# A change to a kernel

A Trainium2 kernel in raw Bass. Each change is traced through the code before it is run; then its result is given, and at the end why.

## The inputs

From the reference program:

~~~python
kernel_name = 'mk_adaln_d2_jaxref_r8_059e0f'
~~~

The reference program's inputs, by name, type and shape:

~~~text
L0_attn_x: float32 [1, 2048, 128]
L0_attn_norm_g: float32 [128]
L0_attn_norm_b: float32 [128]
L0_attn_qw: float32 [128, 128]
L0_attn_kw: float32 [128, 128]
L0_attn_vw: float32 [128, 128]
L0_attn_ow: float32 [128, 128]
L0_attn_ob: float32 [128]
L0_attn_ffn_norm_g: float32 [128]
L0_attn_ffn_norm_b: float32 [128]
L0_attn_w1: float32 [256, 128]
L0_attn_b1: float32 [256]
L0_attn_w2: float32 [128, 256]
L0_attn_b2: float32 [128]
L0_ffn_w_router: float32 [128, 8]
L0_ffn_w1: float32 [8, 128, 512]
L0_ffn_b1: float32 [8, 512]
L0_ffn_w2: float32 [8, 512, 128]
L0_ffn_b2: float32 [8, 128]
L0_c: float32 [1, 128]
L0_wmod: float32 [128, 768]
L1_attn_W_in: float32 [512, 128]
L1_attn_conv_w: float32 [256, 1, 4]
L1_attn_conv_b: float32 [256]
L1_attn_A_log: float32 [256, 16]
L1_attn_W_dt: float32 [256, 64]
L1_attn_b_dt: float32 [256]
L1_attn_W_B: float32 [16, 128]
L1_attn_W_C: float32 [16, 128]
L1_attn_W_out: float32 [128, 256]
L1_ffn_w_freq_real: float32 [128, 128]
L1_ffn_w_freq_imag: float32 [128, 128]
L1_ffn_bias: float32 [128]
L1_c: float32 [1, 128]
L1_wmod: float32 [128, 768]
~~~

## The kernel

This version passes the check below. Parts that the changes do not touch are left out, as marked.

~~~python
from contextlib import ExitStack
import numpy as np
import concourse.bass as bass
from concourse import mybir
ALU = mybir.AluOpType
ACT = mybir.ActivationFunctionType
AX = mybir.AxisListType
F32 = mybir.dt.float32
F32R = mybir.dt.float32r
BF16 = mybir.dt.bfloat16
P = 128
T = 2048
D = 128
TC = 512
NC = T // TC
NJ = TC // P
HEADS = 16
DH = D // HEADS
E = 8
HID = 512
NK = HID // P
NG = 6
NS = 16
DI = 256
ND = DI // P
# ... lines 26 to 29 left out
NR = DH // 2
# ... lines 31 to 33 left out
WIDTHS = [512, 512, 512, 512]
NL = len(WIDTHS)
ALONE = (NL * E - AHEAD) // 2 * 2
TOT = (ALONE + NP - 1) // NP * NP
COLS = ["norm_g", "norm_b", "ob", "ffn_g", "ffn_b", "b1_0", "b1_1", "b2", "conv_b0", "conv_b1",
        "b_dt0", "b_dt1", "c0", "c1", "gamma"]
COL = {n: i for i, n in enumerate(COLS)}
def build(nc, a, out):
    ctx = ExitStack()
    with ctx:
# ... lines 44 to 49 left out
        cols = sb("cols", [P, len(COLS)])
        ident = sb("ident", [P, P])
# ... lines 52 to 64 left out
        a_neg = sb("a_neg", [P, ND, NS])
        w_fft = sb("w_fft", [P, P])
        bias_row = sb("bias_row", [P, P])
        mods = sb("mods", [P, 8])
        gates = sb("gates", [P, 4, P])
# ... lines 70 to 76 left out
        wts = sb("wts", [P, NL, P])
# ... lines 78 to 81 left out
        ones = sbe("ones", [P, 8])
        group_avg = sbe("group_avg", [P, P])
        dft = sbe("dft", [P, 3, P])
# ... lines 85 to 88 left out
        w_o = sbe("w_o", [P, P])
        w_f1 = sbe("w_f1", [P, 2, P])
        w_f2 = sbe("w_f2", [P, 2, P])
        w_freq = sbe("w_freq", [P, 2, P])
        g_freq = sbe("g_freq", [P, 2, P])
        silu_c = sbe("silu_c", [P, 2])
        silu_cb = sbe("silu_cb", [P, 2, P])
# ... lines 96 to 112 left out
        nrm = sbe("nrm", [P, 2 * NJ])
        rnm = sbe("rnm", [P, 2 * NJ])
        x3T = sbe("x3T", [P, 2, TC])
        S = sbe("S", [P, DH, TC])
        q2 = sbe("q2", [P, 2, TC])
        rb = sbe("rb", [P, 4, TC])
        w_mod = S[:, 0:3, :].rearrange("p a b -> p (a b)").rearrange("p (l n) -> p l n", l=2)
        Qsb = sbe("Qsb", [P, 4, TC])
        ln0_x = Qsb[:, :, :].rearrange("p a (j d) -> p (a j) d", d=D)
        ZA = sbe("ZA", [P, 2, TC])
# ... lines 123 to 154 left out
        pO, pY0, pY1, pB = (ps(n) for n in ("pO", "pY0", "pY1", "pB"))
        pH01 = ctx.enter_context(nc.psum_tensor("pH01", [P, 2, TC], F32))
        pH0, pH1 = pH = [pH01[:, 0, :], pH01[:, 1, :]]
        pCT = ctx.enter_context(nc.psum_tensor("pCT", [P, 2, TC], F32))
        pC, pQ = pCT[:, 0, :], pCT[:, 1, :]
        pY = [pY0, pY1]
        PS = pH + pY
        pT = pH1
# ... lines 163 to 178 left out
        def tail_bank(c):
            return [(stage_bank(p, at)) for p, stages in later_stages() for at, stage, q, *_ in stages
                    if stage == "project" and q == c][0]
        def totals(p):
            return p + 1 - TOT
        def summed(c):
            return NP * (c + 1) <= TOT
        def sums(p):
# ... lines 187 to 198 stand in the diff
            mam_st mam_cd mam_bB mam_ub mam_dA mam_sc mam_z mam_zs  mam_y mam_y2 mam_o mam_x
            fft_o fft_b fft_x vec_chain act_chain pool_chain out_done""".split()
        s = {n: sem(n) for n in names}
# ... lines 202 to 208 stand in the diff
            def inner(p):
                c, k = divmod(p, NP)
                tail, front = c - 1, c + 1
                plan = []
                if 0 <= tail:
                    plan += [(1, "mid", "gate", tail), (2, "A", "project", tail), (2, "end", "tail_x", tail),
# ... lines 215 to 226 left out
                return [stage for when, *stage in plan if when == k]
# ... lines 228 to 231 left out
            last = NL - 1
            for stage in (("A", "total", NL * NP - 1), ("end", "gate", last), ("A", "project", last), ("end", "tail_x", last),
                          ("end", "bias", last), ("mid", "ln_last", last), ("A", "fill", 4),
                          ("A", "ln_turn", last, 2), ("A", "fill", 1), ("A", "fft", last)):
                yield (NL * NP, [stage])
        turns = [(0, 0)] + [(k[0], c) for _, stages in later_stages() for at, stage, c, *k in stages if stage == "ln_turn"]
# ... lines 238 to 249 stand in the diff
            sp.dma_start(w_f2[:, :, :], a["w_f2"]).then_inc(s["ld_ffn"], 16)
            sp.dma_start(w_router[:, :], a["w_router"]).then_inc(s["ld_moe"], 16)
            sp.dma_start(w_e1[:, :, :], a["w_e1"]).then_inc(s["ld_moe"], 16)
            sp.dma_start(w_e2[:, :, :], a["w_e2"]).then_inc(s["ld_moe"], 16)
            sp.dma_start(b_e1[:, :], a["b_e1"]).then_inc(s["ld_moe"], 16)
            sp.dma_start(b_e2[:, :, :], a["b_e2"]).then_inc(s["ld_moe"], 16)
            for n, t in (("w_in", w_in), ("w_dt", w_dt), ("w_bc", w_bc), ("w_out", w_out), ("a_log", a_neg),
                         ("w_freq", w_freq), ("conv_row", w_cx), ("part_row", part_row), ("later", later), ("dft", dft)):
                src = a[n].to_broadcast([P, ND, TAPS, P]) if n == "conv_row" else a[n]
                sp.dma_start(t[:], src).then_inc(s["ld_mam"], 16)
            ov = out.rearrange("(b p) d -> p b d", p=P)
            def store(c):
                sp.wait_ge(s["fft_x"], c + 1)
                sp.dma_start(rows_of(ov, c), outb[:, 0:blocks(c), :]).then_inc(s["out_done"], 16)
            for c in range(NL):
                w = WIDTHS[c]
                sp.wait_ge(s["mam_bcs"], c + 1)
                sp.dma_start(c_rows[c][:, 0:w], BCf[NS:2 * NS, c % 2, 0:w]).then_inc(s["mam_cd"], 16)
                sp.wait_ge(s["mam_cd"], 16 * (c + 1))
                for k in range(NP):
                    p = NP * c + k
                    if p >= NCB:
                        sp.wait_ge(s["mam_z"], 2 * (p - NCB + 1))
                    rows = c_rows[c:c + 1, 2 * k:2 * k + 2, 0:w].to_broadcast([P, 2, w])
                    q = p % NCB
                    sp.dma_start(Crow[:, 2 * q:2 * q + 2, 0:w], rows).then_inc(mam_c[q], 16)
# ... lines 276 to 278 left out
            sp.wait_ge(s["out_done"], 16 * NL)
        @block.gpsimd
        def _(pool):
            chain = [0]
            def link(ins):
                ins.then_inc(s["pool_chain"], 1)
                chain[0] += 1
                pool.wait_ge(s["pool_chain"], chain[0])
# ... lines 287 to 306 left out
            def output(p, o):
                m, w = 2 * p + o, WIDTHS[p // NP]
                c, k = divmod(p, NP)
                part = slice(2 * o, 2 * o + 2)
# ... lines 311 to 324 left out
                pool.tensor_tensor(Z, Hs[:, 2 * o:2 * o + 2, 0:w],
                                   Crow[:, 2 * (p % NCB) + o:2 * (p % NCB) + o + 1, 0:w].to_broadcast([P, ND, w]),
                                   ALU.mult).then_inc(s["mam_z"], 1)
                done["mam_z"] = m + 1
            def add_up(p):
# ... lines 330 to 336 left out
                pool.dma_start(Acc[:, c % 2, :, 0:w], [Zev, ZS][p % 2][:, :, 0:w], accum_op=ALU.add).then_inc(mam_s[p % 2], 16)
            link(pool.memset(mhalf[:, :], -0.5))
            pool.memset(ones[:, :], 1.0).then_inc(s["set_pool"], 1)
            for c in range(NC):
                jj = slice(c * NJ, (c + 1) * NJ)
                pool.wait_ge(s["ln_stats"], c + 1)
                link(pool.tensor_scalar(ln0_ve[:, jj], ln0_mv[:, jj, 1], EPS, None, ALU.add))
# ... lines 344 to 346 left out
            def expert_weights(q):
                if q == 0:
                    pool.wait_ge(s["ld_moe"], 16 * NMO)
                    pool.wait_ge(s["set_dve"], 3)
                gb = gates[:, 1:2, :]
                part = slice(E * NK // NC * q, E * NK // NC * (q + 1))
                pool.tensor_tensor(w_e2[:, part, :], w_e2[:, part, :], gb.to_broadcast([P, E * NK // NC, P]),
                                   ALU.mult).then_inc(s["set_pool"], 1)
                part = slice(E // NC * q, E // NC * (q + 1))
                pool.wait_ge(s["w_hi"], q + 1)
                pool.tensor_tensor(w_e1l[:, part, :], w_e1[:, part, :], w_e1h[:, part, :].bitcast(F32),
                                   ALU.subtract).then_inc(s["set_pool"], 1)
                if q == 0:
                    pool.tensor_tensor(b_e2[:, :, :], b_e2[:, :, :], gb.to_broadcast([P, NJ, P]),
                                       ALU.mult).then_inc(s["set_pool"], 1)
            pool.wait_ge(s["ld_mam"], 16 * NMA)
            pool.tensor_copy(sel[:, :], part_row[:, :]).then_inc(s["set_pool"], 1)
            for d in range(ND):
                pool.tensor_tensor(w_cx[:, d, :, :], w_cx[:, d, :, :], w_in[:, d:d + 1, :].to_broadcast([P, TAPS, P]),
                                   ALU.mult).then_inc(s["conv_w"], 1)
# ... lines 367 to 372 stand in the diff
                        pool.wait_ge(s["att_zs"], R)
                    pool.tensor_tensor(ZA[:, :, :], Qsb[:, 2 * (R % 2):2 * (R % 2) + 2, :], S[:, 2 * r:2 * r + 2, :],
                                       ALU.mult).then_inc(s["att_zo"], 1)
                    pool.wait_ge(s["att_zo"], R + 1)
                    if R >= 2:
                        pool.wait_ge(s["att_ow"], R - 1)
                    pool.tensor_tensor(ZAs[:, R % 2, :], ZA[:, 0, :], ZA[:, 1, :], ALU.add).then_inc(s["att_zs"], 1)
# ... lines 380 to 385 left out
            pool.tensor_tensor(w_out[:, :, :], w_out[:, :, :], gates[:, 2:3, :].to_broadcast([P, ND, P]),
                               ALU.mult).then_inc(s["set_pool"], 1)
            ln(0)
            def bias(c):
# ... lines 390 to 393 left out
                pool.tensor_tensor(outb[:, 0:J, :], rows_of(X, c), bias_row[:, None, :].to_broadcast([P, J, D]),
                                   ALU.add).then_inc(s["fft_b"], 1)
# ... lines 396 to 402 left out
            def rows(c):
# ... lines 404 to 410 left out
                link(pool.tensor_copy(st, bc))
                link(pool.tensor_tensor(st[32:64, :], bc[32:64, :], st[32:64, :], ALU.subtract))
                link(pool.tensor_tensor(P1[64:96, 0:w], bc[64:96, :], st[64:96, :], ALU.subtract))
# ... lines 414 to 416 left out
            def gate(c):
# ... lines 418 to 424 left out
                pool.tensor_tensor(Acc[:, c % 2, 0:2, 0:w], Acc[:, c % 2, 0:2, 0:w], Acc[:, c % 2, 2:4, 0:w],
                                   ALU.add).then_inc(s["mam_zs"], 1)
                pool.wait_ge(s["mam_zs"], c + 1)
                done["mam_zs"] = c + 1
                for d in range(ND):
                    pool.tensor_tensor(y2[:, d, 0:w], Acc[:, c % 2, d, 0:w], half_of(gz, c)[:, d, :],
                                       ALU.mult).then_inc(s["mam_y2"], 1)
# ... lines 432 to 445 left out
        def _(vec):
            chain = [0]
            L = [0]
            def link(ins):
                ins.then_inc(s["vec_chain"], 1)
                chain[0] += 1
                vec.wait_ge(s["vec_chain"], chain[0])
# ... lines 453 to 455 left out
            def ln_stats(c):
# ... lines 457 to 461 left out
                link(ins)
# ... lines 463 to 465 left out
            def ln_last(c):
# ... lines 467 to 469 left out
                for j in range(blocks(c)):
                    ins = vec.tensor_scalar(ln_x[:, j, :], rows_of(X, c)[:, j, :], ln_mv[:, j, 0:1], ln_rs[:, j:j + 1],
                                            ALU.subtract, ALU.mult)
                ins.then_inc(s["ln_xn"], 1)
            def gn(g, gamma, beta):
                link(vec.bn_aggr(gn_mv[:, :], gn_st[:, :, :].rearrange("p c k -> p (c k)")))
                vec.tensor_copy(gn_me[:, 0:1], gn_mv[:, 0:1])
                vec.scalar_tensor_tensor(gn_me[:, 1:2], gn_mv[:, 0:1], gn_mv[:, 0:1], gn_mv[:, 1:2],
                                         ALU.mult, ALU.add).then_inc(s["gn_m"], 1)
                vec.wait_ge(s["gn_mm"], g + 1)
                link(vec.tensor_copy(gn_g[:, :], pO[:, 0:2]))
                link(vec.scalar_tensor_tensor(gn_ve[:, :], gn_g[:, 0:1], gn_g[:, 0:1], gn_g[:, 1:2],
                                              ALU.mult, ALU.subtract))
                vec.tensor_scalar(gn_ve[:, :], gn_ve[:, :], -1.0, EPS, ALU.mult, ALU.add).then_inc(s["gn_v"], 1)
                vec.wait_ge(s["gn_r"], g + 1)
                link(vec.tensor_tensor(gn_sb[:, 0:1], gn_rs[:, :], col(gamma), ALU.mult))
                link(vec.scalar_tensor_tensor(gn_sb[:, 1:2], gn_g[:, 0:1], gn_sb[:, 0:1], col(beta),
                                              ALU.mult, ALU.subtract))
                vec.tensor_scalar(gn_sb[:, 1:2], gn_sb[:, 1:2], -1.0, None, ALU.mult).then_inc(s["gn_ready"], 1)
            def ln0_stats(c):
                vec.wait_ge(ld_x[c], 16)
                for j in range(c * NJ, (c + 1) * NJ):
                    ins = vec.bn_stats(ln0_st[:, j, :], X[:, j, :])
                link(ins)
                for j in range(c * NJ, (c + 1) * NJ):
                    ins = vec.bn_aggr(ln0_mv[:, j, :], ln0_st[:, j, :])
                ins.then_inc(s["ln_stats"], 1)
            def modulation(l):
                vec.wait_ge(s["mod_mm"], 2 * l + 2)
                vec.tensor_copy(mods[:, 4 * l:4 * l + 4], [pT, pB][l][:, 0:4])
# ... lines 500 to 562 stand in the diff
                    if c:
                        vec.wait_ge(s["att_zo"], R - NR + 1)
                    for o in range(2):
                        i = 2 * r + o
                        vec.wait_ge(s["att_kb"], 2 * R + o + 1)
                        sig(vec.tensor_tensor(pH[o][:, :], pH[o][:, :], vp[:, :], ALU.mult), "att_u", 2 * R + o + 1)
# ... lines 569 to 589 stand in the diff
                sig(vec.tensor_tensor(Xc, Xc, j4([pB, pC][c % 2][:, :]), ALU.add), "ffn_x1", c + 1)
            for c in range(NC):
                vec.wait_ge(s["ffn_o"], c + 1)
                if c >= 2:
                    vec.wait_ge(s["ffn_tok"], c - 1)
                vec.scalar_tensor_tensor(x3T[:, c % 2, :], pY[c % 2][:, :], col("b2"), hT[:, c, :], ALU.add,
                                         ALU.add).then_inc(s["ffn_x3"], 1)
# ... lines 597 to 601 left out
            def route(c, b):
# ... lines 603 to 606 left out
                def over(v):
                    return v[:, :, None].to_broadcast([P, J, E])
                link(vec.tensor_reduce(mx, logits, AX.X, ALU.max))
                vec.tensor_tensor(lg[:, 0:J, :], logits, over(mx), ALU.subtract).then_inc(s["moe_lg"], 1)
                vec.wait_ge(s["moe_ex"], c + 1)
                link(vec.tensor_reduce(sm, ex[:, 0:J, :], AX.X, ALU.add))
                link(vec.reciprocal(rs, sm))
                link(vec.tensor_tensor(pr[:, 0:J, :], ex[:, 0:J, :], over(rs), ALU.mult))
                full = [P, J, E, E]
                G, M = cmp_[:, 0, 0:J, :, :], cmp_[:, 1, 0:J, :, :]
                link(vec.tensor_tensor(G, pr[:, 0:J, None, :].to_broadcast(full), pr[:, 0:J, :, None].to_broadcast(full), ALU.is_gt))
                link(vec.tensor_tensor(M, G, later[:, None, :, 0:E].to_broadcast(full), ALU.mult))
                link(vec.tensor_tensor(G, M, M.rearrange("p t i j -> p t j i"), ALU.subtract))
                link(vec.tensor_reduce(rank[:, 0:J, :], G, AX.X, ALU.add))
                link(vec.tensor_tensor(rank[:, 0:J, :], rank[:, 0:J, :], later[:, None, :, E].to_broadcast([P, J, E]), ALU.is_lt))
                sig(vec.tensor_tensor(wts[:, c, 0:J * E].rearrange("p (t e) -> p t e", e=E), rank[:, 0:J, :], pr[:, 0:J, :],
                                      ALU.mult), "moe_w", c + 1)
            def weigh(c, b):
                vec.wait_ge(s["moe_bias"], c + 1)
                Xc = rows_of(X, c)
                sig(vec.tensor_tensor(Xc, Xc, tokens(PS[b], c), ALU.add), "moe_xb", c + 1)
            def moe_acc(g):
                c, e = divmod(g, E)
                vec.wait_ge(s["moe_g2"], NK * (g + 1))
                for j in range(blocks(c)):
                    Xj = rows_of(X, c)[:, j, :]
                    ins = vec.scalar_tensor_tensor(Xj, pO[:, j * P:(j + 1) * P], wts[:, c, j * E + e:j * E + e + 1], Xj,
# ... lines 634 to 640 left out
            def products(m):
# ... lines 642 to 644 left out
                vec.tensor_tensor(pU[:, :, 0:w], half_of(u, c), pB[:, None, 0:w].to_broadcast([P, ND, w]),
                                  ALU.mult).then_inc(s["mam_ub"], 1)
            def scans(m):
# ... lines 648 to 654 left out
                for d in range(ND):
                    vec.tensor_tensor_scan(Hs[:, 2 * o + d, 0:w], dA[:, 4 * (p % 2) + 2 * o + d, 0:w], pU[:, d, 0:w],
                                           HL[:, d, n:n + 1] if c else 0.0, ALU.mult, ALU.add).then_inc(s["mam_sc"], 1)
# ... lines 658 to 660 left out
            def gate(c):
# ... lines 662 to 664 left out
                for d in range(ND):
                    vec.tensor_tensor(y2[:, d, 0:WIDTHS[c]], pY[d][:, 0:WIDTHS[c]], half_of(gz, c)[:, d, :], ALU.mult).then_inc(s["mam_y2"], 1)
            def tail_x(c):
                vec.wait_ge(s["mam_o"], c + 1)
                Xc = rows_of(X, c)
                sig(vec.tensor_tensor(Xc, Xc, tokens(PS[tail_bank(c)], c), ALU.add), "mam_x", c + 1)
            def fft(c, b):
# ... lines 672 to 674 left out
                sig(vec.tensor_tensor(ob, tokens(PS[b], c), ob, ALU.add), "fft_x", c + 1)
            vec.memset(h3T[:, 0:HALO], 0.0).then_inc(s["mam_hist"], 1)
            def run(p, stages, last):
                for at, stage, c, *k in stages:
# ... lines 679 to 681 left out
                    if stage in ("ln_stats", "ln_last", "step", "gate", "tail_x"):
                        {"ln_stats": ln_stats, "ln_last": ln_last, "step": step, "gate": gate, "tail_x": tail_x}[stage](c)
                    elif stage in ("route", "weigh", "fft"):
                        {"route": route, "weigh": weigh, "fft": fft}[stage](c, b)
# ... lines 686 to 698 left out
        @block.scalar
        def _(act):
            chain = [0]
            L = [0]
            def link(ins):
# ... lines 704 to 714 stand in the diff
                w = WIDTHS[c]
                if high is not None:
                    act.wait_ge(s["h2_lo"], c)
                    act.wait_ge(s["moe_rt"], c)
                    nc.scalar.activation(high, PS[b][:, 0:w], ACT.Identity, bias=mods[:, m:m + 1],
# ... lines 720 to 723 left out
            act.wait_ge(s["set_dve"], 1)
# ... lines 725 to 728 left out
            L[0] = NC
            def xn_of(k, c):
                act.wait_ge(s["gn_ready"], k + 1)
                if c >= 2:
                    act.wait_ge(s["att_qkv" if k == 0 else "ffn_h"], (3 if k == 0 else 2) * (c - 1))
# ... lines 734 to 759 stand in the diff
                    act.wait_ge(s["att_qb"], R + 1)
# ... lines 761 to 768 stand in the diff
                    act.wait_ge(s["ld_moe"], 16 * NMO)
                part = slice(E // NC * c, E // NC * (c + 1))
                nc.scalar.copy(w_e1h[:, part, :], w_e1[:, part, :]).then_inc(s["w_hi"], 1)
            act.wait_ge(s["ld_mam"], 16 * NMA)
            nc.scalar.activation(a_neg[:, :, :], a_neg[:, :, :], ACT.Exp).then_inc(s["exp_A"], 1)
            act.wait_ge(s["set_dve"], 3)
            xn_of(1, 0)
            for c in range(NC):
                if c + 1 < NC:
                    xn_of(1, c + 1)
                for m in range(2):
# ... lines 780 to 782 left out
                    nc.scalar.activation(h1[:, 2 * (c % 2) + m, :], pH[m][:, :], ACT.Silu,
# ... lines 784 to 789 left out
            def turn(c, b):
                act.wait_ge(s["moe_wt"], c + 1)
                nc.scalar.copy(wT[:, :], PS[b][:, P:2 * P]).then_inc(s["moe_wts"], 1)
            def x_part(c, d, b):
# ... lines 794 to 798 left out
                if d and c + 1 < NL:
                    nc.scalar.copy(h3T[:, 0:HALO], h3T[:, w:w + HALO]).then_inc(s["mam_hist"], 1)
            def rows(c, b):
# ... lines 802 to 805 left out
                nc.scalar.copy(BCf[:, c % 2, 0:w], PS[b][0:96, 0:w]).then_inc(s["mam_bcs"], 1)
# ... lines 807 to 825 left out
            def decays(p):
# ... lines 827 to 831 left out
                for r in range(4):
                    n = 2 * k + r // 2
                    nc.scalar.activation(dA[:, 4 * (p % 2) + r, 0:WIDTHS[c]], half_of(dt, c)[:, r % 2, :], ACT.Exp,
                                         scale=a_neg[:, r % 2, n:n + 1]).then_inc(s["mam_dA"], 1)
            def turned(c, which, b):
                ln([h2T, h4T, h4T][which][:, 0:WIDTHS[c]], c, 2 + 2 * which, b, None if which else h2h[:, c, 0:WIDTHS[c]])
            def run(p, stages, places):
                for at, stage, c, *k in stages:
                    if at not in places:
                        continue
                    if stage in ("ln_turn", "route", "turn", "x_part", "rows", "dt_part", "z_part"):
                        {"ln_turn": turned, "route": route, "turn": turn, "x_part": x_part, "rows": rows, "dt_part": dt_part,
                         "z_part": z_part}[stage](c, *k, stage_bank(p, at))
# ... lines 845 to 855 left out
        def _(pe):
            mm = nc.tensor.matmul
# ... lines 858 to 863 left out
            def ln(c, b):
                use(b, "ln_evac", L[0] + 1)
                pe.wait_ge(s["ln_xn"], L[0] + 1)
                for j in range(blocks(c)):
                    ins = nc.tensor.transpose(PS[b][:, j * P:(j + 1) * P], ln_x[:, j, :], ident[:, :])
                ins.then_inc(s["ln_tr"], 1)
                L[0] += 1
# ... lines 871 to 879 stand in the diff
                    mm([pT, pB][l][:, i:i + 1], wm(k), silu_c[:, l:l + 1], start=True, stop=True)
# ... lines 881 to 889 stand in the diff
                for j in range(NJ):
                    ins = nc.tensor.transpose(pCT[:, c % 2, j * P:(j + 1) * P], ln0_x[:, c * NJ + j, :], ident[:, :])
                ins.then_inc(s["ln_tr"], 1)
            L[0] = NC
            def warm(bank, n):
# ... lines 895 to 932 stand in the diff
            def out_part(R):
# ... lines 934 to 939 stand in the diff
                if R >= NR * NC:
# ... lines 941 to 978 stand in the diff
            def ffn_tok(c):
                pe.wait_ge(s["ffn_x3"], c + 1)
                if c >= 2:
                    pe.wait_ge(s["ffn_x1"], c - 1)
                for j in range(NJ):
                    ins = mm([pB, pC][c % 2][:, j * P:(j + 1) * P], x3T[:, c % 2, j * P:(j + 1) * P], diag_ga[:, :],
                             start=True, stop=True)
                ins.then_inc(s["ffn_tok"], 1)
            for c in range(NC):
                pe.wait_ge(s["xn_ready"], NC + c + 1)
# ... lines 989 to 999 stand in the diff
                        pe.wait_ge(s["ffn_x3"], c - 1)
                    ins = mm(pY[c % 2][:, :], w_f2[:, m, :], h1[:, 2 * (c % 2) + m, :], start=(m == 0), stop=(m == 1))
                ins.then_inc(s["ffn_o"], 1)
            ln(0, 1)
            ffn_tok(NC - 1)
            def route(c, b):
                pe.wait_ge(s["ln_evac"], E0[c])
                if c == 0:
                    pe.wait_ge(s["ld_moe"], 16 * NMO)
                h = h2T[:, :]
                use(b, "moe_lg", c + 1)
                for j in range(blocks(c)):
                    ins = mm(PS[b][:, j * E:(j + 1) * E], h[:, j * P:(j + 1) * P], w_router[:, :], start=True, stop=True)
                ins.then_inc(s["moe_rt"], 1)
            def turn(c, b):
                pe.wait_ge(s["moe_w"], c + 1)
                use(b, "moe_wts", c + 1)
                nc.tensor.transpose(PS[b][:, P:2 * P], wts[:, c, :], ident[:, :]).then_inc(s["moe_wt"], 1)
            def weigh(c, b):
                pe.wait_ge(s["moe_wts"], c + 1)
                use(b, "moe_xb", c + 1)
                for j in range(blocks(c)):
                    ins = mm(PS[b][:, j * P:(j + 1) * P], wT[:, :], b_e2[:, j, :], start=True, stop=True)
                ins.then_inc(s["moe_bias"], 1)
            def up(g, k):
                n = NK * g + k
                use(n % 2, "moe_g", n + 1)
                c, part, w = g // E, slice(k * P, (k + 1) * P), WIDTHS[g // E]
# ... lines 1028 to 1031 left out
                mm(pH[n % 2][:, 0:w], w_e1h[:, g % E, part], h2h[:, c, 0:w], start=True, stop=False)
                mm(pH[n % 2][:, 0:w], w_e1h[:, g % E, part], h2l[:, c, 0:w], start=False, stop=False)
                mm(pH[n % 2][:, 0:w], w_e1l[:, g % E, part], h2h[:, c, 0:w], start=False, stop=True).then_inc(s["moe_h"], 1)
# ... lines 1035 to 1084 left out
            def x_part(c, d, b):
# ... lines 1086 to 1091 left out
                for k in range(TAPS):
                    ins = mm(PS[b][:, 0:w], w_cx[:, d, k, :], h3T[:, k:k + w], start=(k == 0), stop=(k == TAPS - 1))
                ins.then_inc(s["mam_xp"], 1)
            def rows(c, b):
                pe.wait_ge(s["ln_evac"], E1[c])
                use(b, "mam_bcs", c + 1)
                mm(PS[b][0:96, 0:WIDTHS[c]], w_bc[:, :], h4T[:, 0:WIDTHS[c]], start=True, stop=True).then_inc(s["mam_bc"], 1)
            def dt_part(c, d, b):
                pe.wait_ge(s["ln_evac"], E1[c])
                use(b, "mam_dt", 2 * c + d + 1)
                mm(PS[b][:, 0:WIDTHS[c]], w_dt[:, d, :], h4T[:, 0:WIDTHS[c]], start=True, stop=True).then_inc(s["mam_dtp"], 1)
            def z_part(c, d, b):
                use(b, "mam_gz", 2 * c + d + 1)
                mm(PS[b][:, 0:WIDTHS[c]], w_in[:, ND + d, :], h4T[:, 0:WIDTHS[c]], start=True, stop=True).then_inc(s["mam_zp"], 1)
            def row_b(m):
# ... lines 1107 to 1109 left out
                    pe.wait_ge(s["mam_st"], c + 1)
                if m:
                    pe.wait_ge(s["mam_ub"], m)
                mm(pB[:, 0:w], sel[:, n:n + 1].to_broadcast([96, P]), ST[:, c % 2, 0:w], start=True, stop=True).then_inc(s["mam_bB"], 1)
            def total(p, o):
                if not 0 <= p < NL * NP or not alone(p):
# ... lines 1116 to 1122 stand in the diff
                    use(3, "mam_y", 1)
                Z = [Zev, ZS][p % 2]
                pe.wait_ge(s["mam_z"], 2 * p + o + 1)
                for d in range(ND):
                    ins = mm(pY[d][:, 0:w], ident[:, :], Z[:, 2 * o + d, 0:w], start=(k == 0 and o == 0),
                             stop=(k == NP - 1 and o == 1))
                if o:
                    ins.then_inc(s["mam_y"], 1)
            def fill(n):
                pe.wait_ge(s[held[2][0]], held[2][1])
                warm(pY0, n)
# ... lines 1134 to 1136 left out
            def project(c, b):
# ... lines 1138 to 1141 left out
                for j in range(blocks(c)):
                    for d in range(ND):
                        ins = mm(PS[b][:, j * P:(j + 1) * P], y2[:, d, j * P:(j + 1) * P], w_out[:, d, :],
                                 start=(d == 0), stop=(d == 1))
                ins.then_inc(s["mam_o"], 1)
            def fft(c, b):
                use(b, "fft_x", c + 1)
                pe.wait_ge(s["ln_evac"], E2[c])
                for j in range(blocks(c)):
                    ins = mm(PS[b][:, j * P:(j + 1) * P], h4T[:, j * P:(j + 1) * P], w_fft[:, :], start=True, stop=True)
# ... lines 1152 to 1155 left out
            def run(p, stages, places):
                for at, stage, *k in stages:
                    if at in places and stage in mine:
                        mine[stage](*k, stage_bank(p, at))
            for p, stages in later_stages():
                pair(p, stages)
def constants():
    n = np.arange(D)
    turn = 2 * np.pi * (np.outer(n, n) % D) / D
    dft = np.stack([np.cos(turn), np.sin(turn), -np.sin(turn)], 1).astype(np.float32)
# ... lines 1166 to 1173 left out
def kernel(**inputs):
# ... lines 1175 to 1183 left out
    cols = {
# ... lines 1185 to 1222 left out
~~~

## The check

Each version is built for the chip and then run in the instruction-level simulator with its race detector on. The run must end, and the outputs must be finite and agree with the reference within bounds. A version can fail by a data race, a semaphore race, a deadlock, NaN or inf, wrong values, a read of memory that it has not written, or a refusal by the build. The simulator fills memory that was never written with NaN and refuses most reads of bytes that still belong to an earlier tile. The race detector takes semaphore waits and drains, with what follows from them, as order. Queue order serves between TensorE's matmuls and transposes, except in the row-tile case below; on another engine it does not order a compute instruction's write after an earlier compute instruction's read, whatever the distance. It also counts as data races, when nothing orders them, two engines on one PSUM bank and 32-partition quadrant, reads included; two matmuls from different row tiles of one tiling mode into one bank and quadrant; and two Pool instructions in which different Q7 cores both read or both write the same 16 partitions, the cores being counted from each operand's start partition. A wait on an engine's compute instruction covers its earlier compute instructions. Most reads of SBUF or PSUM bytes last written under another tensor's name are refused, padding included.

## Change 1, to the kernel above

~~~diff
--- before.py
+++ after.py
@@ -187,12 +187,12 @@
             return len([q for q in range(min(p + 1, TOT)) if q % 2 == p % 2 and q % NP])
         def col(n):
             return cols[:, COL[n]:COL[n] + 1]
-        names = """ld_small ld_attn ld_ffn ld_moe ld_mam
+        names = """ld_cols ld_ident ld_mod0 ld_mod1 ld_small ld_attn ld_ffn ld_moe ld_mam
             silu_c_ready mod_mm set_cb set_dve set_pool w_hi h2_hi h2_lo fr_mm fr_sb fft_mm fft_w exp_A neg_A
             ln_stats ln_rstd ln_xn ln_tr ln_evac conv_w
             gn_m gn_mm gn_v gn_r gn_ready xn_ready
             att_pick att_qkv att_sq att_hi att_lo att_ss att_nr att_r att_rb att_rbs att_vp
-            att_kb att_qb att_qs att_u att_sc att_zo att_zs att_ow att_x2
+            att_kb att_qb att_qs att_u att_sc att_zo att_zs att_zl att_ow att_x2
             ffn_h ffn_silu ffn_o ffn_x3 ffn_tok ffn_x1
             moe_rt moe_lg moe_ex moe_w moe_wt moe_wts moe_bias moe_xb moe_h moe_g moe_g2 moe_acc
             mam_hist mam_xp mam_zp mam_gz mam_dtp mam_bc mam_bcs mam_xc mam_dt mam_u
@@ -202,7 +202,7 @@
         ld_x = [sem(f"ld_x{c}") for c in range(NC)]
         mam_c = [sem(f"mam_c{i}") for i in range(NCB)]
         mam_s = [sem(f"mam_s{i}") for i in range(2)]
-        NSM, NAT, NFF, NMO, NMA = 6, 2, 2, 5, 10
+        NSM, NAT, NFF, NMO, NMA = 2, 2, 2, 5, 10
         c_rows = nc.dram_tensor("c_rows", (NL, NS, TC), F32).ap()
         block = ctx.enter_context(nc.Block())
         def later_stages():
@@ -238,12 +238,12 @@
         E0, E1, E2 = ({c: NC + i + 1 for i, (which, c) in enumerate(turns) if which == n} for n in range(3))
         @block.sync
         def _(sp):
-            sp.dma_start(cols[:, :], a["cols"]).then_inc(s["ld_small"], 16)
+            sp.dma_start(cols[:, :], a["cols"]).then_inc(s["ld_cols"], 16)
             xv = a["x"].rearrange("(c j p) d -> c p j d", c=NC, j=NJ)
             for c in range(NC):
                 sp.dma_start(X[:, c * NJ:(c + 1) * NJ, :], xv[c]).then_inc(ld_x[c], 16)
                 if c == 0:
-                    sp.dma_start(ident[:, :], a["ident"]).then_inc(s["ld_small"], 16)
+                    sp.dma_start(ident[:, :], a["ident"]).then_inc(s["ld_ident"], 16)
             sp.dma_start(w_qkv[:, :, :], a["w_qkv"]).then_inc(s["ld_attn"], 16)
             sp.dma_start(w_o[:, :], a["w_o"]).then_inc(s["ld_attn"], 16)
             sp.dma_start(w_f1[:, :, :], a["w_f1"]).then_inc(s["ld_ffn"], 16)
@@ -367,6 +367,8 @@
             for c in range(NC):
                 for r in range(NR):
                     R = NR * c + r
+                    if R == NR * NC - 1:
+                        break
                     pool.wait_ge(s["att_qs"], R + 1)
                     pool.wait_ge(s["att_sc"], 2 * R + 2)
                     if R:
@@ -500,63 +502,71 @@
                 link(vec.tensor_copy(gates[:, 2 * l:2 * l + 2, :], [pO, pY0][l][:, 0:256].rearrange("p (g d) -> p g d", g=2)))
                 mc = mods[:, 4 * l:4 * l + 4].rearrange("p (a b) -> p a b", b=2)[:, :, 1]
                 vec.tensor_scalar(mc, mc, 1.0, None, ALU.add).then_inc(s["set_dve"], 1)
-            def clamp_gates():
+            def gate_sizes():
                 link(vec.tensor_scalar(gate_t[:, :, :], gates[:, :, :], 0.0, 2.0, ALU.is_ge, ALU.mult))
                 link(vec.scalar_tensor_tensor(gates[:, :, :], gates[:, :, :], -1.0, gates[:, :, :], ALU.mult, ALU.max))
                 link(vec.tensor_scalar(gates[:, :, :], gates[:, :, :], 0.25, None, ALU.max))
+            def gate_signs():
                 link(vec.scalar_tensor_tensor(gates[:, :, :], gate_t[:, :, :], -1.0, gates[:, :, :], ALU.add, ALU.mult))
                 vec.tensor_tensor(diag_ga[:, :], ident[:, :], gates[:, 0, :], ALU.mult)
                 vec.tensor_tensor(bias_row[:, :], bias_row[:, :], gates[:, 3, :], ALU.mult).then_inc(s["set_dve"], 1)
-            ln0_stats(0)
-            vec.wait_ge(s["silu_c_ready"], 1)
-            vec.tensor_copy(silu_cb[:, 0, :], silu_c[:, 0:1].to_broadcast([P, P])).then_inc(s["set_cb"], 1)
-            vec.tensor_copy(silu_cb[:, 1, :], silu_c[:, 1:2].to_broadcast([P, P])).then_inc(s["set_cb"], 1)
-            for c in range(1, NC):
-                ln0_stats(c)
-            modulation(0)
-            for c in range(NC):
+            def ln0_apply(c):
                 vec.wait_ge(s["ln_rstd"], c + 1)
                 vec.wait_ge(s["ln_stats"], c + 1)
                 for j in range(c * NJ, (c + 1) * NJ):
                     ins = vec.tensor_scalar(ln0_x[:, j, :], X[:, j, :], ln0_mv[:, j, 0:1], ln0_rs[:, j:j + 1],
                                             ALU.subtract, ALU.mult)
                 ins.then_inc(s["ln_xn"], 1)
+            vec.wait_ge(s["silu_c_ready"], 1)
+            vec.tensor_copy(silu_cb[:, 0, :], silu_c[:, 0:1].to_broadcast([P, P])).then_inc(s["set_cb"], 1)
+            vec.tensor_copy(silu_cb[:, 1, :], silu_c[:, 1:2].to_broadcast([P, P])).then_inc(s["set_cb"], 1)
+            ln0_stats(0)
+            ln0_apply(0)
+            ln0_stats(1)
+            modulation(0)
+            ln0_stats(2)
+            ln0_stats(3)
+            for c in range(1, NC):
+                ln0_apply(c)
             L[0] = NC
-            modulation(1)
             for c in range(NC):
                 vec.wait_ge(s["ln_evac"], c + 1)
                 ins = vec.bn_stats(gn_st[:, c, :], hT[:, c, :])
             link(ins)
             gn(0, "norm_g", "norm_b")
+            modulation(1)
             def qk_parts(c):
-                for k in range(2):
-                    vec.wait_ge(s["att_hi"], 2 * c + k + 1)
-                    vec.wait_ge(s["att_sq"], 2 * c + k + 1)
+                for i, k in enumerate((1, 0)):
+                    vec.wait_ge(s["att_hi"], 2 * c + i + 1)
                     vec.tensor_tensor(qk_lo[:, 2 * (c % 2) + k, :], pY[k][:, :], qk_hi[:, 2 * (c % 2) + k, :].bitcast(F32),
                                       ALU.subtract).then_inc(s["att_lo"], 1)
-            def norms(c):
-                vec.wait_ge(s["att_nr"], c + 1)
-                link(vec.tensor_scalar(nrm[:, :], nrm[:, :], 1e-12, None, ALU.max))
-                vec.reciprocal(rnm[:, :], nrm[:, :]).then_inc(s["att_r"], 1)
+            def norms(c, i=None):
+                part = slice(0, 2 * NJ) if i is None else slice(NJ * i, NJ * i + NJ)
+                vec.wait_ge(s["att_nr"], 2 * c + (2 if i is None else i + 1))
+                n = nrm[:, part]
+                link(vec.scalar_tensor_tensor(n, n, 1e-12, n, ALU.max, ALU.max))
+                vec.reciprocal(rnm[:, part], n).then_inc(s["att_r"], 1)
             def values(c):
                 vec.wait_ge(s["att_qkv"], 3 * c + 3)
-                vec.wait_ge(s["att_rbs"], 2 * c + 2)
+                vec.wait_ge(s["att_rbs"], 2 * c + 1)
                 sig(vec.tensor_tensor(vp[:, :], pB[:, :], rb[:, 2 * (c % 2) + 1, :], ALU.mult), "att_vp", c + 1)
             def finish(c):
                 vec.wait_ge(s["att_ow"], NR * (c + 1))
+                vec.wait_ge(s["att_rbs"], 2 * c + 2)
                 link(vec.scalar_tensor_tensor(pO[:, :], pO[:, :], float(1.0 / np.sqrt(DH)), rb[:, 2 * (c % 2), :],
                                               ALU.mult, ALU.mult))
                 sig(vec.scalar_tensor_tensor(hT[:, c, :], pO[:, :], col("ob"), hT[:, c, :], ALU.add, ALU.add),
                     "att_x2", c + 1)
                 link(vec.bn_stats(gn_st[:, c, :], hT[:, c, :]))
-            vec.memset(wts[:, :, :], 0.0)
             vec.tensor_copy(pick[:, :, :].rearrange("p i (h v) -> p i h v", v=DH),
                             ident[:, :].rearrange("p (h i) -> p i h", i=DH)[:, :, :, None].to_broadcast([P, DH, HEADS, DH])
                             ).then_inc(s["att_pick"], 1)
+            gate_sizes()
             qk_parts(0)
-            clamp_gates()
-            norms(0)
+            norms(0, 0)
+            gate_signs()
             values(0)
+            norms(0, 1)
             for c in range(NC):
                 for r in range(NR):
                     R = NR * c + r
@@ -569,21 +579,28 @@
                         sig(vec.tensor_tensor_scan(S[:, i, :], col("gamma").to_broadcast([P, TC]), pH[o][:, :],
                                                    S[:, i, TC - 1:TC] if c else 0.0, ALU.mult, ALU.add),
                             "att_sc", 2 * R + o + 1)
+                        if r == 1 and o == 0 and c + 1 < NC:
+                            qk_parts(c + 1)
                         if r == 2 and o == 0 and c:
                             finish(c - 1)
-                    if c + 1 < NC and r < NR - 1:
-                        [qk_parts, norms, lambda c: None][r](c + 1)
+                        if r == 3 and o == 0 and c + 1 < NC:
+                            norms(c + 1)
                 if c + 1 < NC:
                     values(c + 1)
-            vec.wait_ge(s["fr_mm"], 2)
-            vec.tensor_copy(g_freq[:, 0, :], pH0[:, 0:P]).then_inc(s["fr_sb"], 1)
-            vec.tensor_copy(g_freq[:, 1, :], pH1[:, 0:P]).then_inc(s["fr_sb"], 1)
+            vec.wait_ge(s["att_qs"], NR * NC)
+            vec.wait_ge(s["att_zs"], NR * NC - 1)
+            vec.tensor_tensor(ZA[:, :, :], Qsb[:, 2:4, :], S[:, DH - 2:DH, :], ALU.mult).then_inc(s["att_zl"], 1)
             finish(NC - 1)
             gn(1, "ffn_g", "ffn_b")
+            vec.wait_ge(s["fr_mm"], 2)
+            vec.tensor_copy(g_freq[:, 0, :], pQ[:, 0:P]).then_inc(s["fr_sb"], 1)
+            vec.tensor_copy(g_freq[:, 1, :], pQ[:, P:2 * P]).then_inc(s["fr_sb"], 1)
+            vec.wait_ge(s["exp_A"], 1)
+            vec.scalar_tensor_tensor(a_neg[:, :, :], a_neg[:, :, :], -2.0, a_neg[:, :, :], ALU.mult,
+                                     ALU.add).then_inc(s["neg_A"], 1)
+            vec.memset(wts[:, :, :], 0.0)
             vec.wait_ge(s["fft_mm"], 1)
-            vec.scalar_tensor_tensor(w_fft[:, :], pH0[:, 0:P], 1.0 / D, gates[:, 3, :], ALU.mult, ALU.mult).then_inc(s["fft_w"], 1)
-            vec.wait_ge(s["exp_A"], 1)
-            vec.tensor_scalar(a_neg[:, :, :], a_neg[:, :, :], -1.0, None, ALU.mult).then_inc(s["neg_A"], 1)
+            vec.scalar_tensor_tensor(w_fft[:, :], pQ[:, 2 * P:3 * P], 1.0 / D, gates[:, 3, :], ALU.mult, ALU.mult).then_inc(s["fft_w"], 1)
             def ffn_x1(c):
                 vec.wait_ge(s["ffn_tok"], c + 1)
                 Xc = X[:, c * NJ:(c + 1) * NJ, :]
@@ -704,11 +721,11 @@
                 ins.then_inc(s["act_chain"], 1)
                 chain[0] += 1
                 act.wait_ge(s["act_chain"], chain[0])
-            act.dma_start(w_mod[:, 0, :], a["w_mod0"]).then_inc(s["ld_small"], 16)
+            act.dma_start(w_mod[:, 0, :], a["w_mod0"]).then_inc(s["ld_mod0"], 16)
             act.dma_start(group_avg[:, :], a["group_avg"]).then_inc(s["ld_small"], 16)
             act.dma_start(bias_row[:, :], a["fft_bias"].to_broadcast([P, P])).then_inc(s["ld_small"], 16)
-            act.dma_start(w_mod[:, 1, :], a["w_mod1"]).then_inc(s["ld_small"], 16)
-            act.wait_ge(s["ld_small"], 16 * NSM)
+            act.dma_start(w_mod[:, 1, :], a["w_mod1"]).then_inc(s["ld_mod1"], 16)
+            act.wait_ge(s["ld_cols"], 16)
             nc.scalar.activation(silu_c[:, :], cols[:, COL["c0"]:COL["c0"] + 2], ACT.Silu).then_inc(s["silu_c_ready"], 1)
             def ln(dest, c, m, b, high=None):
                 act.wait_ge(s["ln_tr"], L[0] + 1)
@@ -734,26 +751,28 @@
                 nc.scalar.activation(xn[:, c % 2, :], hT[:, c, :], ACT.Identity, bias=gn_sb[:, 1:2],
                                      scale=gn_sb[:, 0:1]).then_inc(s["xn_ready"], 1)
             def qk_parts(c):
-                for k in range(2):
-                    act.wait_ge(s["att_qkv"], 3 * c + k + 1)
+                for i, k in enumerate((1, 0)):
+                    act.wait_ge(s["att_qkv"], 3 * c + i + 1)
                     if c >= 2:
                         act.wait_ge(s["att_qb"], NR * (c - 1))
                     nc.scalar.copy(qk_hi[:, 2 * (c % 2) + k, :], pY[k][:, :]).then_inc(s["att_hi"], 1)
                     nc.scalar.activation(q2[:, k, :], pY[k][:, :], ACT.Square).then_inc(s["att_sq"], 1)
-            def norms(c):
-                act.wait_ge(s["att_ss"], c + 1)
-                nc.scalar.activation(nrm[:, :], pY1[:, 0:2 * NJ], ACT.Sqrt).then_inc(s["att_nr"], 1)
-            def spread(c):
-                for k in range(2):
-                    act.wait_ge(s["att_rb"], 2 * c + k + 1)
-                    if c >= 2:
-                        act.wait_ge(s["att_x2"], c - 1)
-                    nc.scalar.copy(rb[:, 2 * (c % 2) + k, :], pY[k][:, :]).then_inc(s["att_rbs"], 1)
+            def norms(c, i):
+                act.wait_ge(s["att_ss"], 2 * c + i + 1)
+                nc.scalar.activation(nrm[:, NJ * i:NJ * i + NJ], pY[1 - i][:, 0:NJ], ACT.Sqrt).then_inc(s["att_nr"], 1)
+            def spread(c, i):
+                act.wait_ge(s["att_rb"], 2 * c + i + 1)
+                if c >= 2:
+                    act.wait_ge(s["att_x2"], c - 1)
+                nc.scalar.copy(rb[:, 2 * (c % 2) + 1 - i, :], pY[1 - i][:, :]).then_inc(s["att_rbs"], 1)
+            act.wait_ge(s["ld_small"], 16 * NSM)
+            nc.scalar.activation(nrm[:, 0:1], group_avg[:, 0:1], ACT.Sqrt)
             xn_of(0, 0)
             qk_parts(0)
+            norms(0, 0)
+            spread(0, 0)
+            norms(0, 1)
             xn_of(0, 1)
-            norms(0)
-            spread(0)
             for c in range(NC):
                 for r in range(NR):
                     R = NR * c + r
@@ -761,8 +780,13 @@
                     if R >= 2:
                         act.wait_ge(s["att_zo"], R - 1)
                     nc.scalar.copy(Qsb[:, 2 * (R % 2):2 * (R % 2) + 2, :], pCT[:, :, :]).then_inc(s["att_qs"], 1)
-                    if c + 1 < NC and r < NR - 1:
-                        [qk_parts, norms, spread][r](c + 1)
+                    if R == 0:
+                        spread(0, 1)
+                    if c + 1 < NC and r == 0:
+                        qk_parts(c + 1)
+                    if c + 1 < NC and r >= 2:
+                        [norms, spread][r - 2](c + 1, 0)
+                        [norms, spread][r - 2](c + 1, 1)
                 if c + 2 < NC:
                     xn_of(0, c + 2)
                 if c == 0:
@@ -871,9 +895,9 @@
             def gn(g):
                 pe.wait_ge(s["gn_m"], g + 1)
                 mm(pO[:, 0:2], group_avg[:, :], gn_me[:, :], start=True, stop=True).then_inc(s["gn_mm"], 1)
-            pe.wait_ge(s["ld_small"], 16 * NSM)
-            pe.wait_ge(s["set_cb"], 2)
-            for l in range(2):
+            def modulation(l):
+                pe.wait_ge(s[["ld_mod0", "ld_mod1"][l]], 16)
+                pe.wait_ge(s["set_cb"], 2)
                 def wm(k):
                     return w_mod[:, l, k * P:(k + 1) * P]
                 for i, k in enumerate((0, 1, 3, 4)):
@@ -881,9 +905,11 @@
                 for i, k in enumerate((2, 5)):
                     ins = mm([pO, pY0][l][:, i * P:(i + 1) * P], silu_cb[:, l, :], wm(k), start=True, stop=True)
                     ins.then_inc(s["mod_mm"], 1)
+            modulation(0)
+            pe.wait_ge(s["ld_ident"], 16)
             for c in range(NC):
                 if c == 1:
-                    pe.wait_ge(s["set_dve"], 1)
+                    modulation(1)
                 if c >= 2:
                     pe.wait_ge(s["ln_evac"], c - 1)
                 pe.wait_ge(s["ln_xn"], c + 1)
@@ -895,38 +921,36 @@
                 for _ in range(n):
                     mm(bank[:, :], ident[:, :], X[:, 0:NJ, :], start=True, stop=True)
             warm(pH0, 2)
-            pe.wait_ge(s["set_dve"], 2)
+            pe.wait_ge(s["ld_small"], 16 * NSM)
+            pe.wait_ge(s["set_dve"], 1)
             gn(0)
             warm(pH0, 3)
             pe.wait_ge(s["ld_attn"], 16 * NAT)
             pe.wait_ge(s["set_pool"], 1)
-            pe.wait_ge(s["att_pick"], 1)
+            pe.wait_ge(s["set_dve"], 2)
             def qkv(c):
                 pe.wait_ge(s["xn_ready"], c + 1)
                 if c:
                     pe.wait_ge(s["att_rbs"], 2 * c)
-                for k in range(2):
+                for k in (1, 0):
                     mm(pY[k][:, :], w_qkv[:, k, :], xn[:, c % 2, :], start=True, stop=True).then_inc(s["att_qkv"], 1)
             def v_part(c):
                 if c:
                     pe.wait_ge(s["att_vp"], c)
                 mm(pB[:, :], w_qkv[:, 2, :], xn[:, c % 2, :], start=True, stop=True).then_inc(s["att_qkv"], 1)
-            def norms(c):
-                v_part(c)
-                pe.wait_ge(s["att_sq"], 2 * c + 2)
-                pe.wait_ge(s["att_lo"], 2 * c + 2)
-                for k in range(2):
-                    for j in range(NJ):
-                        ins = mm(pY1[:, k * NJ + j:k * NJ + j + 1], q2[:, k, j * P:(j + 1) * P], ones[:, 0:1],
-                                 start=True, stop=True)
+            def norms(c, i):
+                k = 1 - i
+                pe.wait_ge(s["att_sq"], 2 * c + i + 1)
+                pe.wait_ge(s["att_lo"], 2 * c + i + 1)
+                for j in range(NJ):
+                    ins = mm(pY[k][:, j:j + 1], q2[:, k, j * P:(j + 1) * P], ones[:, 0:1], start=True, stop=True)
                 ins.then_inc(s["att_ss"], 1)
-            def spread(c):
-                pe.wait_ge(s["att_r"], c + 1)
-                for k in range(2):
-                    for j in range(NJ):
-                        r = rnm[:, k * NJ + j:k * NJ + j + 1].to_broadcast([P, P])
-                        ins = mm(pY[k][:, j * P:(j + 1) * P], r, ident[:, :], start=True, stop=True)
-                    ins.then_inc(s["att_rb"], 1)
+            def spread(c, i):
+                pe.wait_ge(s["att_r"], c + 2 if c else i + 1)
+                for j in range(NJ):
+                    r = rnm[:, i * NJ + j:i * NJ + j + 1].to_broadcast([P, P])
+                    ins = mm(pY[1 - i][:, j * P:(j + 1) * P], r, ident[:, :], start=True, stop=True)
+                ins.then_inc(s["att_rb"], 1)
             def replicate(bank, c, k, i):
                 mm(bank, pick[:, i, :], qk_hi[:, 2 * (c % 2) + k, :], start=True, stop=False)
                 return mm(bank, pick[:, i, :], qk_lo[:, 2 * (c % 2) + k, :], start=False, stop=True)
@@ -934,6 +958,11 @@
                 c, r = divmod(R, NR)
                 if r == 0 and c:
                     pe.wait_ge(s["att_x2"], c)
+                if R == NR * NC - 1:
+                    pe.wait_ge(s["att_zl"], 1)
+                    mm(pO[:, :], w_o[:, :], ZA[:, 0, :], start=False, stop=False)
+                    mm(pO[:, :], w_o[:, :], ZA[:, 1, :], start=False, stop=True).then_inc(s["att_ow"], 1)
+                    return
                 pe.wait_ge(s["att_zs"], R + 1)
                 mm(pO[:, :], w_o[:, :], ZAs[:, R % 2, :], start=(r == 0), stop=(r == NR - 1)).then_inc(s["att_ow"], 1)
             def k_row(R, o):
@@ -941,38 +970,48 @@
                     return
                 c, r = divmod(R, NR)
                 if r == 0:
-                    pe.wait_ge(s["att_lo"], 2 * c + 2)
+                    pe.wait_ge(s["att_lo"], 2 * c + 1)
                 if R:
                     pe.wait_ge(s["att_sc"], 2 * R + o - 1)
                 replicate(pH[o], c, 1, 2 * r + o).then_inc(s["att_kb"], 1)
-            for stage in (qkv, norms, spread):
-                stage(0)
+            qkv(0)
+            v_part(0)
+            norms(0, 0)
+            pe.wait_ge(s["att_pick"], 1)
             k_row(0, 0)
+            spread(0, 0)
             k_row(0, 1)
+            norms(0, 1)
             for c in range(NC):
                 for r in range(NR):
                     R = NR * c + r
                     if R:
                         pe.wait_ge(s["att_qs"], R)
+                    if r == 0:
+                        pe.wait_ge(s["att_lo"], 2 * c + 2)
                     replicate(pC, c, 0, 2 * r)
                     replicate(pQ, c, 0, 2 * r + 1).then_inc(s["att_qb"], 1)
+                    if R == 0:
+                        spread(0, 1)
                     k_row(R + 1, 0)
-                    if c + 1 < NC and r < NR - 1:
-                        [qkv, norms, spread][r](c + 1)
+                    if c + 1 < NC and r == 0:
+                        qkv(c + 1)
+                    if c + 1 < NC and r == 2:
+                        v_part(c + 1)
+                    if c + 1 < NC and r >= 2:
+                        [norms, spread][r - 2](c + 1, 0)
+                        [norms, spread][r - 2](c + 1, 1)
                     k_row(R + 1, 1)
                     if R >= 2:
                         out_part(R - 2)
+            out_part(NR * NC - 2)
             pe.wait_ge(s["ld_mam"], 16 * NMA)
-            pe.wait_ge(s["att_sc"], 2 * NR * NC)
+            out_part(NR * NC - 1)
+            pe.wait_ge(s["att_qs"], NR * NC)
             for k in range(2):
-                mm(pH[k][:, 0:P], w_freq[:, k, :], dft[:, 0, :], start=True, stop=False)
-                mm(pH[k][:, 0:P], w_freq[:, 1 - k, :], dft[:, 1 + k, :], start=False, stop=True).then_inc(s["fr_mm"], 1)
-            out_part(NR * NC - 2)
-            pe.wait_ge(s["fr_sb"], 2)
-            mm(pH0[:, 0:P], g_freq[:, 0, :], dft[:, 0, :], start=True, stop=False)
-            mm(pH0[:, 0:P], g_freq[:, 1, :], dft[:, 2, :], start=False, stop=True).then_inc(s["fft_mm"], 1)
-            out_part(NR * NC - 1)
-            warm(pB, 3)
+                mm(pQ[:, k * P:k * P + P], w_freq[:, k, :], dft[:, 0, :], start=True, stop=False)
+                mm(pQ[:, k * P:k * P + P], w_freq[:, 1 - k, :], dft[:, 1 + k, :], start=False, stop=True).then_inc(s["fr_mm"], 1)
+            warm(pB, 2)
             gn(1)
             warm(pB, 3)
             pe.wait_ge(s["ld_ffn"], 16 * NFF)
@@ -989,11 +1028,13 @@
                 for m in range(2):
                     if c:
                         pe.wait_ge(s["ffn_silu"], 2 * c + m - 1)
-                    elif m == 0:
-                        pe.wait_ge(s["fft_w"], 1)
                     mm(pH[m][:, :], w_f1[:, m, :], xn[:, c % 2, :], start=True, stop=True).then_inc(s["ffn_h"], 1)
                 if c:
                     ffn_tok(c - 1)
+                else:
+                    pe.wait_ge(s["fr_sb"], 2)
+                    mm(pQ[:, 2 * P:3 * P], g_freq[:, 0, :], dft[:, 0, :], start=True, stop=False)
+                    mm(pQ[:, 2 * P:3 * P], g_freq[:, 1, :], dft[:, 2, :], start=False, stop=True).then_inc(s["fft_mm"], 1)
                 for m in range(2):
                     pe.wait_ge(s["ffn_silu"], 2 * c + m + 1)
                     if m == 0 and c >= 2:
@@ -1116,7 +1157,7 @@
                     return
                 c, k = divmod(p, NP)
                 w = WIDTHS[c]
-                if k == 0 and o == 0 and c:
+                if k == 0 and o == 0 and c and not summed(c - 1):
                     pe.wait_ge(s["mam_y2"], 2 * c)
                 if p == TOT and o == 0:
                     use(2, "mam_y", 1)
~~~

### Trace

1. Hunks in order.
 - Names: adds `ld_cols ld_ident ld_mod0 ld_mod1 att_zl`; NSM goes from 6 to 2.
 - sync: `cols` and `ident` loads get their own semaphores.
 - Pool: breaks out at R = 15, leaving out the last ZA/ZAs pair.
 - Vector setup: `gate_sizes`/`gate_signs` split, `ln0_apply`, `modulation(1)` after `gn(0)`, new stats order.
 - Vector attention: `qk_parts` runs k = 1, then 0, with one wait removed; `norms` in halves for chunk 0; `values` and `finish` take new `att_rbs` counts.
 - Vector loop: stages hang after scans; the last ZA product is on Vector; `g_freq` and `w_fft` come from pQ; a_neg negated by a new form.
 - Scalar: `ld_mod0/1`, a Sqrt into `nrm[:, 0:1]`, k order 1, 0, per-half `norms`/`spread`.
 - PE: `modulation(l)` split, per-half `norms`/`spread`, last `out_part` as two matmuls, Fourier products in pQ.
 - `total`: the `mam_y2` wait now depends on `summed(c - 1)`.

2. Loads. `ld_small` now has `group_avg` and `bias_row`, 32 in all, matching `16 * NSM`. Every other semaphore carries one DMA and is awaited at 16. Vector reads `cols` after `silu_c_ready`, which Scalar posts after `act.wait_ge(s["ld_cols"], 16)`. Vector reads `ident` in `pick` after `ln_evac`, hence after `ln_tr`, and PE waited for `ld_ident` before those transposes. `bias_row` is touched in `gate_signs`, after `gn_mm` 1, before which PE executed `pe.wait_ge(s["ld_small"], 16 * NSM)`. All three chains hold.

3. Does the setup order deadlock? Vector posts `set_cb` 2, then ln0_stats(0); Pool gets `ln_stats` 1, and ln0_apply(0) waits `ln_rstd` 1 (the increment is in lines left out). PE's modulation(0) needs `ld_mod0` and `set_cb` 2 and posts `mod_mm` 2; Vector's modulation(0) waits for 2 and posts `set_dve` 1, which frees Scalar's evacuation. PE's modulation(1) at c = 1 posts `mod_mm` 4 with no need of Vector beyond `set_cb`. Vector reads pB and pY0 in modulation(1) after `gn(0)`; PE's `qkv(0)` waits `set_dve` 2 before writing pY0. `gn(0)` on PE rewrites pO after `set_dve` 1. No cycle, and no bank is reused early.

4. The Sqrt into `nrm[:, 0:1]` is followed by norms(0, 0) writing `nrm[:, 0:4]` on the same engine. Between them stands `att_ss` 1, behind `att_sq` 1, a later Scalar instruction whose wait covers the Sqrt. Ordered.

5. `qk_parts`. Scalar, for i = 0, k = 1, runs `nc.scalar.copy(qk_hi[:, 2 * (c % 2) + k, :], pY[k][:, :]).then_inc(s["att_hi"], 1)`, then `nc.scalar.activation(q2[:, k, :], pY[k][:, :], ACT.Square).then_inc(s["att_sq"], 1)`. Both read bank pY1 on all partitions. Vector before the change waited `att_hi` and `att_sq`, each at `2 * c + k + 1`. Now only `vec.wait_ge(s["att_hi"], 2 * c + i + 1)` is left before the subtract reads `pY[k][:, :]`.

 First trip, c = 0, i = 0: the copy completes, `att_hi` = 1, Vector starts reading pY1. Scalar's Square on pY1 is the very next instruction, and `att_sq` is still 0. Is the Square ordered before the subtract? Vector's wait reaches only the copy and what precedes it; the Square is later on the Scalar queue. Is the subtract ordered before the Square? Scalar waits nothing between the copy and the Square.

 Second trip, i = 1, k = 0: `att_hi` 2 covers the Square of pY1 but not the Square of pY0, and the subtract reads pY0. The same gap opens again.

 Does another Vector wait stand in? For c = 0 the instructions ahead are `pick` and `gate_sizes`, whose waits concern earlier work; nothing there depends on `att_sq` 1. In the loop (c + 1 = 1..3) `qk_parts(c + 1)` sits after the scan at r = 1, o = 0, whose printed waits are `att_kb` and `att_zo`. PE's wait for `att_sq` of that chunk is in `norms(c + 1, i)`, at r = 2, and it also needs `att_lo` from this subtract, so it comes later. Nothing closes the gap for any chunk.

 Both accesses are reads, but the Trainium skill's PSUM page states that ScalarE reading and VectorE reading one bank × quadrant at once raises the collision error, and the check counts reads. This is an unordered bank conflict.

6. Is the PE side of the same stage sound? `norms(c, i)` waits `att_sq` and `att_lo` at 2c + i + 1 before overwriting pY[k], so both readers are finished. `spread` waits `att_r`: 1 and 2 for chunk 0, then c + 2, against increments 1, 2, 3, 4, 5. Sound.

7. Loop liveness at c = 0. R = 1: Vector makes `att_lo` 4. R = 2: PE's norms(1, ·) have `att_lo` 3 and 4. R = 3: k_row(4, 0) needs `att_sc` 7, then `spread(1, 0)` needs `att_r` 3, which Vector posts after scan (3, 0), whose `att_kb` 7 was issued at R = 2. `values(1)` needs `att_rbs` 3, from Scalar's spread(1, 0). `finish(0)` at R = 6 needs `att_ow` 4, from out_part(3) at R = 5. No cycle appears.

8. Tail. Pool stops with `att_zo` and `att_zs` at 15. Vector waits `att_qs` 16 and `att_zs` 15, writes ZA and posts `att_zl`; PE closes pO with `start=False` twice and posts `att_ow` 16. Scalar's largest `att_zo` wait is 14. pQ products follow `att_qs` 16. -2a + a equals -a, so `a_neg` keeps its value. The shortened `total` wait concerns chunks summed on Pool, whose gate reads Acc and not pY; `use(2, "mam_y", 1)` remains at p = TOT. No second fault stands out.

9. Weighing: the pY1 conflict in chunk 0 arises on every schedule, since the Square and the subtract are both released by the one copy and no wait joins them. It is met in the attention prologue, before any value could be compared. Forecast: the race detector reports the Scalar Square against the Vector subtract on one PSUM bank.

Verdict before the run: it fails with a data race (chance of passing: 5 in 100).

### Result

The version failed with a data race.

~~~text
PsumBankConflict: PSUM bank conflict (core 0): DVE READ(pY1) and the earlier Activation READ(pY1) both use PSUM bank 2, partitions 0-31, and nothing orders them: the earlier instruction is Activation instruction #13 and engine DVE is only synchronized with Activation instructions through #12.
Prior Instruction I-2250 : ACT Activation out=[dt.float32@q2_set+512:[[1024, 128], [1, 512]]] in=[dt.float32@pY1_set:[[512, 128], [1, 512]], 0, 1, 0] func=ActivationFunctionType.Square  update:S[att_sq]++1
Current Instruction I-891 : DVE TensorTensor wait:S[att_hi]>=1 out=[dt.float32r@qk_lo_set+512:[[2048, 128], [1, 512]]] in=[dt.float32@pY1_set:[[512, 128], [1, 512]], dt.float32@qk_hi_set+512:[[2048, 128], [1, 512]]] op=AluOpType.subtract  update:S[att_lo]++1
~~~

## Trying a fix

Step 5 found it: Activation #13 is the `Square` on `pY1`, synchronization reaches only #12, the copy behind `att_hi` 1, and DVE's subtract reads bank 2. The `att_sq` wait must return in Vector's `qk_parts`, counted with `i` to suit the k order 1, 0.

~~~diff
--- before.py
+++ after.py
@@ -539,4 +539,5 @@
                 for i, k in enumerate((1, 0)):
                     vec.wait_ge(s["att_hi"], 2 * c + i + 1)
+                    vec.wait_ge(s["att_sq"], 2 * c + i + 1)
                     vec.tensor_tensor(qk_lo[:, 2 * (c % 2) + k, :], pY[k][:, :], qk_hi[:, 2 * (c % 2) + k, :].bitcast(F32),
                                       ALU.subtract).then_inc(s["att_lo"], 1)
~~~

`att_sq` reaches 2c + i + 1 when the Square of the same `pY[k]` completes, so the subtract follows both Scalar reads, for both halves and every chunk. Scalar's Square waits for nothing from this subtract, so no cycle arises. Steps 6 to 8 found the neighbouring banks and the tail ordered. The remaining risk is a second fault in the `pQ` tail or in left-out lines, which the prologue failure would have hidden. Chance of passing: 92 in 100.

The patched version passed the check.

The run confirms that one wait clears the reported conflict and that no second fault shows; the patched version was not run on a chip. It cures the fault, giving up only the overlap of the subtract with the Square. "The `att_sq` wait must return" is too strong: by the code, issuing the Square before the copy would let `att_hi` cover both, though this was not tried.

## Why change 1 failed

Two engines must not use one PSUM bank and 32-partition quadrant at once, reads included; the check applies this, and the Trainium skill's PSUM page says ScalarE-read with VectorE-read raises `PSUM_COLLISION`. Before the change, `vec.wait_ge(s["att_sq"], 2 * c + k + 1)` kept the reads apart. On a chip. Harm comes where the two reads overlap, which is likely as the Square directly follows the copy: colliding reads mostly return wrong data (not run).

The trace in hindsight. Step 5 decided it, and its finding holds. Step 2 overstates with "Every other semaphore carries one DMA": `ld_attn` and `ld_ffn` carry two each, `ld_moe` five, `ld_mam` ten; it holds for `ld_cols`, `ld_ident`, `ld_mod0` and `ld_mod1`. The recounted values in steps 6 and 7 stand: `att_r` reaches 5, and `k_row(4, 0)` needs `att_sc` 7. Step 3 overstates with "no need of Vector beyond `set_cb`": PE reaches `modulation(1)` only after its wait for `ln_xn` 1, which Vector's `ln0_apply(0)` posts; Vector gets there first, so no cycle follows. Step 3 also leans on a left-out `ln_rstd` increment, and step 8's account of Pool's gate partly on left-out lines. The patched version settles those doubts for the check, since it keeps the rest of the change and passes. The trace named no second fault, and the run showed none.

To carry over. When a wait looks redundant because the data it guards comes from another semaphore, list every other engine's access to the same PSUM bank and 32-partition quadrant, reads included, and check that each is still ordered before or after the access that the wait guarded.
